# A change to a kernel

A Trainium2 kernel in Tile for eight cores. Each change is traced through the code before it is run; then its result is given, and at the end why.

## The inputs

From the reference program:

~~~python
kernel_name = 'mk_perceiver_d1_seqx_r8_755cec'
~~~

The reference program's inputs, by name, type and shape, before any split over the cores:

~~~text
x: bfloat16 [16, 64, 512]
ctx_4096: bfloat16 [16, 128, 512]
L0_xattn_Wq: bfloat16 [512, 4096]
L0_xattn_Wk: bfloat16 [512, 512]
L0_xattn_Wv: bfloat16 [512, 512]
L0_xattn_Wo: bfloat16 [4096, 512]
L0_attn_wq: bfloat16 [512, 512]
L0_attn_wk: bfloat16 [512, 512]
L0_attn_wv: bfloat16 [512, 512]
L0_attn_wo: bfloat16 [512, 512]
L0_ffn_router_weight: bfloat16 [64, 512]
L0_ffn_router_bias: bfloat16 [64]
L0_ffn_expert_bias: bfloat16 [64, 512]
~~~

## The kernel

This version passes the check below.

~~~python
import numpy as np
import ml_dtypes
import concourse.bass as bass
from concourse import mybir
from concourse.kernels.custom_comms.mesh import tile_mesh_allgather_device
BF = mybir.dt.bfloat16
F32 = mybir.dt.float32
ALU = mybir.AluOpType
ACTF = mybir.ActivationFunctionType
AX = mybir.AxisListType
NEG = -1.0e30
def input_shard_spec():
    return {
        "x": (("core_a", "core_b", "hbm"), None, None),
        "ctx_4096": (("core_a", "core_b", "hbm"), None, None),
    }
def _tables():
    inv = 1.0 / 10000.0 ** (np.arange(0, 16, 2).astype(np.float32) / 16)
    p = np.arange(128)
    t = np.arange(128) % 64
    f = inv[(p % 16) // 2][:, None] * t[None, :].astype(np.float32)
    cos = np.cos(f)
    sin = np.sin(f) * np.where(p % 2 == 0, -1.0, 1.0)[:, None]
    perm = np.zeros((128, 128), np.float32)
    perm[p, p ^ 1] = 1.0
    hm = (p[:, None] // 16 == np.arange(8)[None, :]).astype(np.float32)
    ident = np.eye(128, dtype=np.float32)
    q = np.arange(128) % 64
    k = np.arange(512) % 64
    cmask = np.where(k[None, :] <= q[:, None], 0.0, NEG)
    return np.concatenate([ident, perm, cos, sin, hm, cmask], 1).astype(ml_dtypes.bfloat16)
def kernel(tc, ins, outs):
    nc = tc.nc
    cb_d = nc.inline_tensor(_tables(), name="cbt")
    V, S, T, G = nc.vector, nc.scalar, nc.tensor, nc.gpsimd
    S.preload_act_table_set("natural_log_exp_and_others")
    with (
        tc.sbuf_pool(name="w", bufs=1) as wp,
        tc.sbuf_pool(name="wk", bufs=2) as kp,
        tc.sbuf_pool(name="st", bufs=4) as sp,
        tc.psum_pool(name="psy", bufs=1) as py,
    ):
        x = wp.tile([128, 512], BF, name="x")
        ctx = wp.tile([128, 2, 512], BF, name="ctx")
        idt = wp.tile([128, 128], BF, name="idt")
        cb = wp.tile([128, 904], BF, name="cb")
        wk = wp.tile([128, 4, 512], BF, name="wk")
        wv = wp.tile([128, 4, 512], BF, name="wv")
        wq = [[wp.tile([128, 4, 512], BF, name=f"wq{g}_{i}") for i in range(2)] for g in range(4)]
        wo = [[wp.tile([128, 4, 512], BF, name=f"wo{g}_{i}") for i in range(2)] for g in range(4)]
        wqr = ins["L0_xattn_Wq"].rearrange("(c p) n -> p c n", p=128)
        wor = ins["L0_xattn_Wo"].rearrange("(c p) n -> p c n", p=128)
        r4 = lambda n: ins[n].rearrange("(c p) n -> p c n", p=128)
        ld = nc.sync.dma_start
        ld(out=x[:], in_=ins["x"].rearrange("b s d -> (b s) d"))
        ld(out=idt[:], in_=cb_d[:, 0:128])
        ld(out=ctx[:], in_=ins["ctx_4096"].rearrange("b k d -> k b d"))
        ld(out=wv[:], in_=r4("L0_xattn_Wv"))
        ld(out=wk[:], in_=r4("L0_xattn_Wk"))
        for g in range(4):
            for i in range(2):
                o = g * 1024 + i * 512
                ld(out=wq[g][i][:], in_=wqr[:, :, o:o + 512])
        def ld_wo(g):
            for i in range(2):
                o = g * 8 + i * 4
                ld(out=wo[g][i][:], in_=wor[:, o:o + 4, :])
        ld_wo(0)
        ld_wo(1)
        aw = {}
        for n in ("wk", "wq"):
            aw[n] = wp.tile([128, 4, 512], BF, name="a" + n)
            ld(out=aw[n][:], in_=r4("L0_attn_" + n))
        ld_wo(2)
        ld_wo(3)
        rw = wp.tile([64, 512], BF, name="rw")
        rbB = wp.tile([128, 64], BF, name="rbB")
        eb = wp.tile([64, 512], BF, name="eb")
        ld(out=cb[:], in_=cb_d[:, 128:1032])
        ld(out=rw[:], in_=ins["L0_ffn_router_weight"][:, :])
        for n in ("wv", "wo"):
            aw[n] = wp.tile([128, 4, 512], BF, name="a" + n)
            ld(out=aw[n][:], in_=r4("L0_attn_" + n))
        ld(out=eb[:], in_=ins["L0_ffn_expert_bias"][:, :])
        ld(out=rbB[:], in_=ins["L0_ffn_router_bias"][:].unsqueeze(0).to_broadcast([128, 64]))
        ident = idt[:]
        perm = cb[:, 0:128]
        cosT = cb[:, 128:256]
        sinT = cb[:, 256:384]
        hm = cb[:, 384:392]
        cmask = cb[:, 392:904]
        epsc = wp.tile([128, 1], F32, name="epsc")
        V.memset(epsc[:], 1e-5)
        onep = wp.tile([128, 128], BF, name="onep")
        onem = wp.tile([128, 128], BF, name="onem")
        V.memset(onep[:], 1.0 / 512)
        V.memset(onem[:], -1.0 / 512)
        BUFS = {"a": 2, "s": 3, "pt": 1, "ot": 1, "m": 2, "t": 2, "z": 3}
        cur = [None]
        def bank(tag, shape, dt=F32, bufs=None):
            bufs = BUFS[tag]
            return cur[0].tile(shape, dt, tag=tag, name=tag, bufs=bufs)
        def ln_stats(src):
            st = sp.tile([128, 6], F32, name="bst")
            mv = sp.tile([128, 2], F32, name="mv")
            V.bn_stats(out=st[:], in_=src)
            V.bn_aggr(out=mv[:], in_=st[:])
            rstd = sp.tile([128, 1], F32, name="rstd")
            S.activation(rstd[:], mv[:, 1:2], ACTF.Ln, bias=epsc[:])
            S.activation(rstd[:], rstd[:], ACTF.Exp, scale=-0.5)
            return mv, rstd
        def ln_apply(out, src, mv, rstd):
            V.tensor_scalar(out, src, mv[:, 0:1], rstd[:], op0=ALU.subtract, op1=ALU.mult)
        def transpose4(dst_fn, src, tag="a"):
            pt = bank(tag, [128, 4, 128], BF)
            for c in range(4):
                T.transpose(pt[:, c, :], src[:, c * 128:(c + 1) * 128], ident)
            dst_fn(pt)
        NP = 6
        pbuf = [[wp.tile([128, 256], BF, name=f"pb{b}_{i}") for i in range(NP)] for b in range(2)]
        for i in range(NP):
            G.memset(pbuf[0][i][:, 192:256], 0.0)
            G.memset(pbuf[1][i][:, 0:64], 0.0)
        hsT = wp.tile([128, 4, 384], BF, name="hsT")
        xn = wp.tile([128, 512], BF, name="xn")
        vs = wp.tile([128, 3, 512], BF, name="vs")
        kt = wp.tile([128, 4, 384], BF, name="kt")
        y = py.tile([128, 4, 128], F32, name="y")
        sc = 1.0 / np.sqrt(128.0)
        qts, otss, pbs, ptsd = {}, {}, {}, {}
        pcount = [0, 0]
        def A(g, i):
            if i == 0:
                qts[g] = kp.tile([128, 2, 8, 64], BF, name="qt")
            ps = bank("a", [128, 4, 2, 64], bufs=1)
            for h in range(4):
                for c in range(4):
                    T.matmul(ps[:, h, :, :], wq[g][i][:, c, h * 128:(h + 1) * 128],
                             hsT[:, c, 128:256], start=(c == 0), stop=(c == 3))
            S.activation(qts[g][:, :, i * 4:(i + 1) * 4, :], ps[:].rearrange("p h b s -> p b h s"), ACTF.Copy, scale=sc)
        def B(u):
            g, b = divmod(u, 2)
            lo = 0 if b == 0 else 64
            pbs[u] = []
            for half in range(2):
                ss = bank("s", [128, 2, 192], bufs=4)
                for j in range(2):
                    hp = half * 2 + j
                    T.matmul(ss[:, j, :], qts[g][:, b, 2 * hp:2 * hp + 2, :], kt[:, g, b * 192:(b + 1) * 192], start=True, stop=True)
                nm = sp.tile([128, 2], F32, name="nm")
                V.tensor_reduce(nm[:], ss[:], axis=AX.X, op=ALU.max, negate=True)
                sm = sp.tile([128, 2], F32, name="sm")
                for j in range(2):
                    pb = pbuf[b][pcount[b] % NP]
                    pcount[b] += 1
                    pbs[u].append(pb)
                    S.activation(pb[:, lo:lo + 192], ss[:, j, :], ACTF.Exp, bias=nm[:, j:j + 1], scale=1.0,
                                 accum_out=sm[:, j:j + 1])
                rs = sp.tile([128, 2], F32, name="rs")
                V.reciprocal(rs[:], sm[:])
                for j in range(2):
                    pb = pbs[u][half * 2 + j]
                    V.tensor_scalar(pb[:, lo:lo + 192], pb[:, lo:lo + 192], rs[:, j:j + 1], None, op0=ALU.mult)
        def C(u):
            pt = bank("pt", [128, 2, 4, 128], BF, bufs=1)
            for hp in range(4):
                for blk in range(2):
                    T.transpose(pt[:, blk, hp, :], pbs[u][hp][:, blk * 128:(blk + 1) * 128], ident)
            ptsd[u] = kp.tile([128, 2, 512], BF, name="pts")
            V.tensor_copy(ptsd[u][:], pt[:].rearrange("p k j q -> p k (j q)"))
        def D(u):
            g, b = divmod(u, 2)
            if b == 0:
                otss[g] = kp.tile([128, 8, 2, 64], BF, name="ots")
            ot = bank("ot", [128, 8, 64], bufs=1)
            vi = (0, 1) if b == 0 else (1, 2)
            for blk in range(2):
                T.matmul(ot[:].rearrange("p h s -> p (h s)"), vs[:, vi[blk], g * 128:(g + 1) * 128], ptsd[u][:, blk, :],
                         start=(blk == 0), stop=(blk == 1))
            S.copy(otss[g][:, :, b, :], ot[:])
        def E0():
            for j in range(4):
                T.matmul(y[:, j, :], x[:, j * 128:(j + 1) * 128], ident, start=(j == 0), stop=False, skip_group_check=True)
        def E(g, i, js=range(4)):
            for j in js:
                for h in range(4):
                    T.matmul(y[:, j, :], wo[g][i][:, h, j * 128:(j + 1) * 128], otss[g][:, i * 4 + h, :, :], start=False,
                             stop=(g == 3 and i == 1 and h == 3), skip_group_check=True)
        with tc.psum_pool(name="psa", bufs=1) as pa, tc.manual_schedule(engines={mybir.EngineType.PE}):
            cur[0] = pa
            transpose4(lambda pt: V.tensor_copy(hsT[:, :, 0:128], pt[:]), ctx[:, 0, :], "s")
            transpose4(lambda pt: S.copy(hsT[:, :, 256:384], pt[:]), ctx[:, 1, :], "s")
            mv, rstd = ln_stats(x[:])
            ln_apply(xn[:], x[:], mv, rstd)
            transpose4(lambda pt: V.tensor_copy(hsT[:, :, 128:256], pt[:]), xn[:], "s")
            def VV(t):
                ps = bank("s", [128, 512])
                for c in range(4):
                    T.matmul(ps[:], hsT[:, c, t * 128:(t + 1) * 128], wv[:, c, :], start=(c == 0), stop=(c == 3))
                V.tensor_copy(vs[:, t, :], ps[:])
            VV(0)
            VV(2)
            VV(1)
            for g in range(4):
                ps = bank("s", [128, 512])
                for c in range(4):
                    T.matmul(ps[:, 0:384], wk[:, c, g * 128:(g + 1) * 128], hsT[:, c, :], start=(c == 0), stop=(c == 3))
                S.copy(kt[:, g, :], ps[:, 0:384])
            A(0, 0)
            A(0, 1)
            E0()
            for u in range(8):
                g, b = divmod(u, 2)
                B(u)
                if u >= 1:
                    C(u - 1)
                if g < 3:
                    A(g + 1, b)
                if u >= 3 and u < 6:
                    E((u - 3) // 2, (u - 3) % 2)
                if u == 7:
                    E(1, 1)
                if u >= 1:
                    D(u - 1)
            E(2, 0)
            C(7)
            E(2, 1)
            D(7)
            for j in range(4):
                E(3, 0, [j])
                E(3, 1, [j])
        vbd = wp.tile([128, 2, 16, 34], BF, name="vbd")
        G.memset(vbd[:], 0.0)
        G.memset(vbd[0:64, :, :, 32:33], 1.0)
        G.memset(vbd[64:128, :, :, 33:34], 1.0)
        wsum = {}
        for n in ("wk", "wq"):
            h0 = kp.tile([128, 512], F32, name="h0")
            h1 = kp.tile([128, 512], F32, name="h1")
            wsum[n] = wp.tile([128, 512], BF, name="ws" + n)
            G.tensor_tensor(h0[:], aw[n][:, 0, :], aw[n][:, 1, :], op=ALU.add)
            G.tensor_tensor(h1[:], aw[n][:, 2, :], aw[n][:, 3, :], op=ALU.add)
            G.tensor_tensor(wsum[n][:], h0[:], h1[:], op=ALU.add)
        BUFS.update({"kq": 2, "pm": 1, "s": 2, "pt": 1, "po": 1})
        with tc.psum_pool(name="psb", bufs=1, reuse_waits="tile") as pb_, tc.manual_schedule(engines={mybir.EngineType.PE}):
            cur[0] = pb_
            rst = sp.tile([64, 6], F32, name="rst")
            rmv = sp.tile([64, 2], F32, name="rmv")
            V.bn_stats(out=rst[:], in_=rw[:])
            V.bn_aggr(out=rmv[:], in_=rst[:])
            rwc = wp.tile([64, 512], BF, name="rwc")
            V.tensor_scalar(rwc[:], rw[:], rmv[:, 0:1], None, op0=ALU.subtract)
            rwT = wp.tile([128, 4, 64], BF, name="rwT")
            xT = wp.tile([128, 4, 128], BF, name="xT")
            sq = wp.tile([128, 4, 128], BF, name="sq")
            for j in range(4):
                if j % 2 == 0:
                    V.tensor_copy(xT[:, j, :], y[:, j, :])
                else:
                    S.copy(xT[:, j, :], y[:, j, :])
                V.tensor_tensor(sq[:, j, :], xT[:, j, :], xT[:, j, :], op=ALU.mult)
            kq = [bank("kq", [128, 2, 2, 128]) for _ in range(2)]
            def KQ(c, js, first=False, last=False):
                for i, n in enumerate(("wk", "wq")):
                    for j in js:
                        T.matmul(kq[c // 2][:, c % 2, i, :], aw[n][:, j, c * 128:(c + 1) * 128], xT[:, j, :],
                                 start=(j == 0 and i == 0 and c % 2 == 0), stop=False, skip_group_check=True)
            def KQm(c):
                for i, n in enumerate(("wk", "wq")):
                    T.matmul(kq[c // 2][:, c % 2, i, :], wsum[n][:, c * 128:(c + 1) * 128], nmB[:],
                             start=False, stop=True, skip_group_check=True)
            KQ(0, (0, 1, 2))
            KQ(1, (0, 1, 2))
            st = bank("pm", [128, 2, 128])
            for j in range(4):
                T.matmul(st[:, 0, :], onem[:], xT[:, j, :], start=(j == 0), stop=(j == 3))
            for j in range(4):
                T.matmul(st[:, 1, :], onep[:], sq[:, j, :], start=(j == 0), stop=(j == 3))
            nmB = wp.tile([128, 128], BF, name="nmB")
            S.copy(nmB[:], st[:, 0, :])
            msq = wp.tile([128, 128], F32, name="msq")
            V.tensor_tensor(msq[:], nmB[:], nmB[:], op=ALU.mult)
            var = wp.tile([128, 128], F32, name="var")
            V.tensor_tensor(var[:], st[:, 1, :], msq[:], op=ALU.subtract)
            V.tensor_scalar(var[:], var[:], 0.0, None, op0=ALU.max)
            S.activation(var[:], var[:], ACTF.Ln, bias=epsc[:])
            rsB = wp.tile([128, 128], BF, name="rsB")
            S.activation(rsB[:], var[:], ACTF.Exp, scale=-0.5)
            cosB = wp.tile([128, 128], BF, name="cosB")
            sinB = wp.tile([128, 128], BF, name="sinB")
            V.tensor_tensor(cosB[:], cosT, rsB[:], op=ALU.mult)
            V.tensor_tensor(sinB[:], sinT, rsB[:], op=ALU.mult)
            xs = wp.tile([128, 4, 128], BF, name="xs")
            b4 = lambda a: a.unsqueeze(1).to_broadcast([128, 4, 128])
            G.tensor_tensor(xs[:], xT[:], b4(nmB[:]), op=ALU.add)
            G.tensor_tensor(xs[:], xs[:], b4(rsB[:]), op=ALU.mult)
            KQ(0, (3,))
            KQ(1, (3,))
            KQ(2, range(4))
            KQ(3, range(4))
            rot = wp.tile([128, 4, 2, 128], BF, name="rot")
            ke = wp.tile([128, 4, 2, 8, 64], BF, name="ke")
            raws = [None] * 4
            b2 = lambda a: a.unsqueeze(1).to_broadcast([128, 2, 128])
            def evac_raw(c):
                raws[c] = kp.tile([128, 2, 128], BF, name="raw", bufs=4)
                S.copy(raws[c][:], kq[c // 2][:, c % 2])
            def perm_rope(c):
                pp = bank("pm", [128, 2, 128])
                T.matmul(pp[:].rearrange("p a t -> p (a t)"), perm, raws[c][:].rearrange("p a t -> p (a t)"), start=True, stop=True)
                t1 = kp.tile([128, 2, 128], BF, name="t1")
                t2 = kp.tile([128, 2, 128], BF, name="t2")
                V.tensor_tensor(t1[:], raws[c][:], b2(cosB[:]), op=ALU.mult)
                V.tensor_tensor(t2[:], pp[:], b2(sinB[:]), op=ALU.mult)
                V.tensor_tensor(rot[:, c], t1[:], t2[:], op=ALU.add)
                for b in range(2):
                    G.tensor_tensor(ke[:, c, b], rot[:, c, 0, b * 64:(b + 1) * 64].unsqueeze(1).to_broadcast([128, 8, 64]),
                                    hm.unsqueeze(2).to_broadcast([128, 8, 64]), op=ALU.mult)
            ss, ps_, on = {}, {}, {}
            onT = wp.tile([128, 4, 128], BF, name="onT")
            def M(c):
                ss[c] = bank("s", [128, 8, 64])
                T.matmul(ss[c][:].rearrange("p h k -> p (h k)"), ident, cmask, start=True, stop=False, skip_group_check=True)
            def SC(c):
                for b in range(2):
                    T.matmul(ss[c][b * 64:(b + 1) * 64].rearrange("p h k -> p (h k)"), rot[:, c, 1, b * 64:(b + 1) * 64],
                             ke[:, c, b].rearrange("p h k -> p (h k)"), start=False, stop=False, skip_group_check=True)
            def N(c):
                nm = sp.tile([128, 8], BF, name="nm8")
                V.tensor_reduce(nm[:], ss[c][:], axis=AX.X, op=ALU.max, negate=True)
                T.matmul(ss[c][:], ident, nm[:].unsqueeze(2).to_broadcast([128, 8, 64]), start=False, stop=True, skip_group_check=True)
                p = kp.tile([128, 4, 128], BF, name="p")
                S.activation(p[:].rearrange("p c k -> p (c k)"), ss[c][:].rearrange("p h k -> p (h k)"), ACTF.Exp, scale=0.25)
                ps_[c] = p
            def TP(c):
                pt = bank("pt", [128, 4, 128], BF)
                for r in range(4):
                    T.transpose(pt[:, r, :], ps_[c][:, r, :], ident)
                pT = kp.tile([128, 4, 128], BF, name="pT")
                S.copy(pT[:], pt[:])
                ps_[c] = pT
            def PV(c):
                po = bank("po", [128, 4, 34])
                for r in range(4):
                    for b in range(2):
                        T.matmul(po[b * 64:(b + 1) * 64, r, :], ps_[c][:, r, b * 64:(b + 1) * 64], vbd[:, b, c * 4 + r, :],
                                 start=True, stop=True)
                rs = sp.tile([128, 4, 2], F32, name="rs8")
                V.reciprocal(rs[:], po[:, :, 32:34])
                on[c] = kp.tile([128, 4, 2, 16], BF, name="on")
                V.tensor_tensor(on[c][:], po[:, :, 0:32].rearrange("p c (t d) -> p c t d", t=2),
                                rs[:].unsqueeze(3).to_broadcast([128, 4, 2, 16]), op=ALU.mult)
            def OT(c):
                pt2 = bank("pt", [128, 128], BF)
                T.transpose(pt2[:], on[c][:].rearrange("p c t d -> p (c t d)"), ident)
                V.tensor_copy(onT[:, c, :], pt2[:])
            def R0():
                T.matmul(y[:].rearrange("p j t -> p (j t)"), ident, xT[:].rearrange("p j t -> p (j t)"), start=True, stop=False,
                         skip_group_check=True)
                for j in range(4):
                    T.matmul(x2[:, j * 128:(j + 1) * 128], xT[:, j, :], ident, start=(j == 0), stop=False, skip_group_check=True)
            def W(c):
                T.matmul(x2[:], onT[:, c, :], aw["wo"][:, c, :], start=False, stop=(c == 3), skip_group_check=True)
                for j in range(4):
                    T.matmul(y[:, j, :], aw["wo"][:, c, j * 128:(j + 1) * 128], onT[:, c, :], start=False, stop=(c == 3),
                             skip_group_check=True)
            def VV2():
                ps = bank("kq", [128, 512])
                for j in range(4):
                    T.matmul(ps[:], xs[:, j, :], aw["wv"][:, j, :], start=(j == 0), stop=(j == 3))
                pv = ps[:].rearrange("p (j t d) -> p j t d", t=2, d=16)
                for b in range(2):
                    for t in range(2):
                        S.copy(vbd[t * 64:(t + 1) * 64, b, :, t * 16:(t + 1) * 16], pv[b * 64:(b + 1) * 64, :, t, :])
            for c in range(4):
                KQm(c)
                evac_raw(c)
            pr = bank("pt", [128, 4, 64], BF)
            for c in range(4):
                T.transpose(pr[:, c, :], rwc[:, c * 128:(c + 1) * 128], ident[0:64, 0:64])
            S.copy(rwT[:], pr[:])
            perm_rope(0)
            M(0)
            perm_rope(1)
            M(1)
            SC(0)
            perm_rope(2)
            VV2()
            N(0)
            SC(1)
            perm_rope(3)
            x2 = bank("kq", [128, 512])
            R0()
            N(1)
            TP(0)
            M(2)
            SC(2)
            PV(0)
            TP(1)
            N(2)
            M(3)
            SC(3)
            OT(0)
            PV(1)
            W(0)
            N(3)
            TP(2)
            OT(1)
            PV(2)
            W(1)
            TP(3)
            OT(2)
            PV(3)
            W(2)
            OT(3)
            W(3)
            st6 = sp.tile([128, 6], F32, name="bst")
            mv = sp.tile([128, 2], F32, name="mv")
            V.bn_stats(out=st6[:], in_=x2[:])
            V.bn_aggr(out=mv[:], in_=st6[:])
            rstd = sp.tile([128, 1], F32, name="rstd")
            S.activation(rstd[:], mv[:, 1:2], ACTF.Ln, bias=epsc[:])
            S.activation(rstd[:], rstd[:], ACTF.Exp, scale=-0.5)
            x2T = wp.tile([128, 4, 128], BF, name="x2T")
            for j in range(4):
                S.copy(x2T[:, j, :], y[:, j, :])
            lg = bank("s", [128, 64])
            for j in range(4):
                T.matmul(lg[:], x2T[:, j, :], rwT[:, j, :], start=(j == 0), stop=(j == 3))
            lgn = wp.tile([128, 64], F32, name="lgn")
            V.scalar_tensor_tensor(lgn[:], lg[:], rstd[:], rbB[:], op0=ALU.mult, op1=ALU.add)
            m8 = sp.tile([128, 8], F32, name="m8")
            V.max(out=m8[:], in_=lgn[:])
            nm = sp.tile([128, 1], F32, name="nmr")
            V.tensor_scalar(nm[:], m8[:, 0:1], -1.0, None, op0=ALU.mult)
            e = wp.tile([128, 64], F32, name="e")
            se = sp.tile([128, 1], F32, name="se")
            S.activation(e[:], lgn[:], ACTF.Exp, bias=nm[:], accum_out=se[:])
            rep = wp.tile([128, 64], F32, name="rep")
            V.match_replace(out=rep[:], in_to_replace=m8[:], in_values=lgn[:], imm_value=-3.0e38)
            wd = wp.tile([128, 64], BF, name="wd")
            ws = sp.tile([128, 1], F32, name="ws")
            V.scalar_tensor_tensor(wd[:], rep[:], -3.0e38, e[:], op0=ALU.is_equal, op1=ALU.mult, accum_out=ws[:])
            pw = bank("pt", [64, 128], BF)
            T.transpose(pw[:], wd[:], ident)
            wdT = wp.tile([64, 128], BF, name="wdT")
            V.tensor_copy(wdT[:], pw[:])
            rse = sp.tile([128, 1], F32, name="rse")
            V.reciprocal(rse[:], se[:])
            a = sp.tile([128, 1], F32, name="a")
            V.scalar_tensor_tensor(a[:], ws[:], rse[:], rstd[:], op0=ALU.mult, op1=ALU.mult)
            bb = sp.tile([128, 1], F32, name="bb")
            V.scalar_tensor_tensor(bb[:], mv[:, 0:1], -1.0, a[:], op0=ALU.mult, op1=ALU.mult)
            a1 = sp.tile([128, 1], F32, name="a1")
            V.tensor_scalar(a1[:], a[:], 1.0, None, op0=ALU.add)
            t = wp.tile([128, 512], F32, name="t")
            S.activation(t[:], x2[:], ACTF.Identity, scale=a1[:], bias=bb[:])
            pm = bank("po", [128, 512])
            T.matmul(pm[:], wdT[:], eb[:], start=True, stop=True)
            fin = wp.tile([128, 512], BF, name="fin")
            V.scalar_tensor_tensor(fin[:], pm[:], rse[:], t[:], op0=ALU.mult, op1=ALU.add)
        every = wp.tile([128, 8, 512], BF, name="every")
        tile_mesh_allgather_device(tc, every[:], fin[:], "R p f -> S p R f", replica_groups=[list(range(8))])
        nc.sync.dma_start(out=outs[0].rearrange("(r b) s d -> (b s) r d", r=8), in_=every[:])
~~~

## The check

Each version is built for the chip and then run in the instruction-level simulator with its race detector on. The run must end, and the outputs must be finite and agree with the reference within bounds. A version can fail by a data race, a semaphore race, a deadlock, NaN or inf, wrong values, a read of memory that it has not written, or a refusal by the build. The simulator fills memory that was never written with NaN and refuses most reads of bytes that still belong to an earlier tile. Tile gives a tile its slot at its first write; tiles of one tag take their slots in the order in which the code first writes them, while other ready work may be reordered; a deadlock over slots is found when the kernel is built. The race detector takes semaphore waits and drains, with what follows from them, as order. Queue order serves between TensorE's matmuls and transposes, except in the row-tile case below; on another engine it does not order a compute instruction's write after an earlier compute instruction's read, whatever the distance. It also counts as data races, when nothing orders them, two engines on one PSUM bank and 32-partition quadrant, reads included; two matmuls from different row tiles of one tiling mode into one bank and quadrant; and two Pool instructions in which different Q7 cores both read or both write the same 16 partitions, the cores being counted from each operand's start partition. A wait on an engine's compute instruction covers its earlier compute instructions. Most reads of SBUF or PSUM bytes last written under another tensor's name are refused, padding included.

## Change 1, to the kernel above

~~~diff
--- before.py
+++ after.py
@@ -23,12 +23,12 @@
     sin = np.sin(f) * np.where(p % 2 == 0, -1.0, 1.0)[:, None]
     perm = np.zeros((128, 128), np.float32)
     perm[p, p ^ 1] = 1.0
-    hm = (p[:, None] // 16 == np.arange(8)[None, :]).astype(np.float32)
+    opar = np.concatenate([np.tile((p // 16) % 2 == t, (128, 1)) for t in range(2)], 1).astype(np.float32)
     ident = np.eye(128, dtype=np.float32)
     q = np.arange(128) % 64
     k = np.arange(512) % 64
     cmask = np.where(k[None, :] <= q[:, None], 0.0, NEG)
-    return np.concatenate([ident, perm, cos, sin, hm, cmask], 1).astype(ml_dtypes.bfloat16)
+    return np.concatenate([ident, perm, cos, sin, opar, cmask], 1).astype(ml_dtypes.bfloat16)
 def kernel(tc, ins, outs):
     nc = tc.nc
     cb_d = nc.inline_tensor(_tables(), name="cbt")
@@ -43,7 +43,7 @@
         x = wp.tile([128, 512], BF, name="x")
         ctx = wp.tile([128, 2, 512], BF, name="ctx")
         idt = wp.tile([128, 128], BF, name="idt")
-        cb = wp.tile([128, 904], BF, name="cb")
+        cb = wp.tile([128, 1152], BF, name="cb")
         wk = wp.tile([128, 4, 512], BF, name="wk")
         wv = wp.tile([128, 4, 512], BF, name="wv")
         wq = [[wp.tile([128, 4, 512], BF, name=f"wq{g}_{i}") for i in range(2)] for g in range(4)]
@@ -76,26 +76,27 @@
         rw = wp.tile([64, 512], BF, name="rw")
         rbB = wp.tile([128, 64], BF, name="rbB")
         eb = wp.tile([64, 512], BF, name="eb")
-        ld(out=cb[:], in_=cb_d[:, 128:1032])
+        ld(out=cb[:], in_=cb_d[:, 128:1280])
         ld(out=rw[:], in_=ins["L0_ffn_router_weight"][:, :])
         for n in ("wv", "wo"):
             aw[n] = wp.tile([128, 4, 512], BF, name="a" + n)
-            ld(out=aw[n][:], in_=r4("L0_attn_" + n))
+        ld(out=aw["wv"][:], in_=r4("L0_attn_wv"))
+        for c in range(4):
+            ld(out=aw["wo"][c * 32:(c + 1) * 32, :, :],
+               in_=ins["L0_attn_wo"][c * 128:(c + 1) * 128, :].rearrange("(r q) n -> q r n", q=32))
         ld(out=eb[:], in_=ins["L0_ffn_expert_bias"][:, :])
         ld(out=rbB[:], in_=ins["L0_ffn_router_bias"][:].unsqueeze(0).to_broadcast([128, 64]))
         ident = idt[:]
         perm = cb[:, 0:128]
         cosT = cb[:, 128:256]
         sinT = cb[:, 256:384]
-        hm = cb[:, 384:392]
-        cmask = cb[:, 392:904]
+        opar = cb[:, 384:640]
+        cmask = cb[:, 640:1152]
         epsc = wp.tile([128, 1], F32, name="epsc")
         V.memset(epsc[:], 1e-5)
-        onep = wp.tile([128, 128], BF, name="onep")
         onem = wp.tile([128, 128], BF, name="onem")
-        V.memset(onep[:], 1.0 / 512)
         V.memset(onem[:], -1.0 / 512)
-        BUFS = {"a": 2, "s": 3, "pt": 1, "ot": 1, "m": 2, "t": 2, "z": 3}
+        BUFS = {"a": 1, "s": 3, "pt": 1, "ot": 1, "m": 2, "t": 2, "z": 3}
         cur = [None]
         def bank(tag, shape, dt=F32, bufs=None):
             bufs = BUFS[tag]
@@ -125,7 +126,8 @@
         xn = wp.tile([128, 512], BF, name="xn")
         vs = wp.tile([128, 3, 512], BF, name="vs")
         kt = wp.tile([128, 4, 384], BF, name="kt")
-        y = py.tile([128, 4, 128], F32, name="y")
+        ys = [py.tile([128, 2, 128], F32, name=f"y{i}") for i in range(2)]
+        yj = lambda j: ys[j // 2][:, j % 2, :]
         sc = 1.0 / np.sqrt(128.0)
         qts, otss, pbs, ptsd = {}, {}, {}, {}
         pcount = [0, 0]
@@ -143,7 +145,7 @@
             lo = 0 if b == 0 else 64
             pbs[u] = []
             for half in range(2):
-                ss = bank("s", [128, 2, 192], bufs=4)
+                ss = bank("s", [128, 2, 192])
                 for j in range(2):
                     hp = half * 2 + j
                     T.matmul(ss[:, j, :], qts[g][:, b, 2 * hp:2 * hp + 2, :], kt[:, g, b * 192:(b + 1) * 192], start=True, stop=True)
@@ -180,11 +182,11 @@
             S.copy(otss[g][:, :, b, :], ot[:])
         def E0():
             for j in range(4):
-                T.matmul(y[:, j, :], x[:, j * 128:(j + 1) * 128], ident, start=(j == 0), stop=False, skip_group_check=True)
+                T.matmul(yj(j), x[:, j * 128:(j + 1) * 128], ident, start=(j % 2 == 0), stop=False, skip_group_check=True)
         def E(g, i, js=range(4)):
             for j in js:
                 for h in range(4):
-                    T.matmul(y[:, j, :], wo[g][i][:, h, j * 128:(j + 1) * 128], otss[g][:, i * 4 + h, :, :], start=False,
+                    T.matmul(yj(j), wo[g][i][:, h, j * 128:(j + 1) * 128], otss[g][:, i * 4 + h, :, :], start=False,
                              stop=(g == 3 and i == 1 and h == 3), skip_group_check=True)
         with tc.psum_pool(name="psa", bufs=1) as pa, tc.manual_schedule(engines={mybir.EngineType.PE}):
             cur[0] = pa
@@ -226,22 +228,24 @@
             C(7)
             E(2, 1)
             D(7)
-            for j in range(4):
-                E(3, 0, [j])
-                E(3, 1, [j])
-        vbd = wp.tile([128, 2, 16, 34], BF, name="vbd")
+            for js in ((0, 1), (2, 3)):
+                E(3, 0, js)
+                E(3, 1, js)
+        vbd = wp.tile([128, 2, 16, 32], BF, name="vbd")
         G.memset(vbd[:], 0.0)
-        G.memset(vbd[0:64, :, :, 32:33], 1.0)
-        G.memset(vbd[64:128, :, :, 33:34], 1.0)
+        onesbd = wp.tile([128, 32], BF, name="onesbd")
+        G.memset(onesbd[:], 0.0)
+        G.memset(onesbd[0:64, 0:16], 1.0)
+        G.memset(onesbd[64:128, 16:32], 1.0)
         wsum = {}
-        for n in ("wk", "wq"):
+        for n in ("wk", "wq", "wv"):
             h0 = kp.tile([128, 512], F32, name="h0")
             h1 = kp.tile([128, 512], F32, name="h1")
             wsum[n] = wp.tile([128, 512], BF, name="ws" + n)
             G.tensor_tensor(h0[:], aw[n][:, 0, :], aw[n][:, 1, :], op=ALU.add)
             G.tensor_tensor(h1[:], aw[n][:, 2, :], aw[n][:, 3, :], op=ALU.add)
             G.tensor_tensor(wsum[n][:], h0[:], h1[:], op=ALU.add)
-        BUFS.update({"kq": 2, "pm": 1, "s": 2, "pt": 1, "po": 1})
+        BUFS.update({"kq": 2, "pm": 1, "s": 3, "x2": 1})
         with tc.psum_pool(name="psb", bufs=1, reuse_waits="tile") as pb_, tc.manual_schedule(engines={mybir.EngineType.PE}):
             cur[0] = pb_
             rst = sp.tile([64, 6], F32, name="rst")
@@ -252,178 +256,159 @@
             V.tensor_scalar(rwc[:], rw[:], rmv[:, 0:1], None, op0=ALU.subtract)
             rwT = wp.tile([128, 4, 64], BF, name="rwT")
             xT = wp.tile([128, 4, 128], BF, name="xT")
-            sq = wp.tile([128, 4, 128], BF, name="sq")
+            for h in range(2):
+                S.copy(xT[:, 2 * h:2 * h + 2, :], ys[h][:])
+            kq = {n: bank("kq", [128, 4, 128]) for n in ("wk", "wq")}
+            def KQ(n, cs, js):
+                for c in cs:
+                    for j in js:
+                        T.matmul(kq[n][:, c, :], aw[n][:, j, c * 128:(c + 1) * 128], xT[:, j, :],
+                                 start=(j == 0 and c == 0), stop=False, skip_group_check=True)
+            def KQm(n):
+                for c in range(4):
+                    T.matmul(kq[n][:, c, :], wsum[n][:, c * 128:(c + 1) * 128], nmB[:], start=False, stop=True, skip_group_check=True)
+            KQ("wk", range(4), (0, 1))
+            mb = bank("pm", [128, 128])
             for j in range(4):
-                if j % 2 == 0:
-                    V.tensor_copy(xT[:, j, :], y[:, j, :])
-                else:
-                    S.copy(xT[:, j, :], y[:, j, :])
-                V.tensor_tensor(sq[:, j, :], xT[:, j, :], xT[:, j, :], op=ALU.mult)
-            kq = [bank("kq", [128, 2, 2, 128]) for _ in range(2)]
-            def KQ(c, js, first=False, last=False):
-                for i, n in enumerate(("wk", "wq")):
-                    for j in js:
-                        T.matmul(kq[c // 2][:, c % 2, i, :], aw[n][:, j, c * 128:(c + 1) * 128], xT[:, j, :],
-                                 start=(j == 0 and i == 0 and c % 2 == 0), stop=False, skip_group_check=True)
-            def KQm(c):
-                for i, n in enumerate(("wk", "wq")):
-                    T.matmul(kq[c // 2][:, c % 2, i, :], wsum[n][:, c * 128:(c + 1) * 128], nmB[:],
-                             start=False, stop=True, skip_group_check=True)
-            KQ(0, (0, 1, 2))
-            KQ(1, (0, 1, 2))
-            st = bank("pm", [128, 2, 128])
+                T.matmul(mb[:], onem[:], xT[:, j, :], start=(j == 0), stop=(j == 3))
+            nmB = wp.tile([128, 128], BF, name="nmB")
+            S.copy(nmB[:], mb[:])
+            x2 = bank("x2", [128, 512])
             for j in range(4):
-                T.matmul(st[:, 0, :], onem[:], xT[:, j, :], start=(j == 0), stop=(j == 3))
-            for j in range(4):
-                T.matmul(st[:, 1, :], onep[:], sq[:, j, :], start=(j == 0), stop=(j == 3))
-            nmB = wp.tile([128, 128], BF, name="nmB")
-            S.copy(nmB[:], st[:, 0, :])
-            msq = wp.tile([128, 128], F32, name="msq")
-            V.tensor_tensor(msq[:], nmB[:], nmB[:], op=ALU.mult)
-            var = wp.tile([128, 128], F32, name="var")
-            V.tensor_tensor(var[:], st[:, 1, :], msq[:], op=ALU.subtract)
-            V.tensor_scalar(var[:], var[:], 0.0, None, op0=ALU.max)
-            S.activation(var[:], var[:], ACTF.Ln, bias=epsc[:])
-            rsB = wp.tile([128, 128], BF, name="rsB")
-            S.activation(rsB[:], var[:], ACTF.Exp, scale=-0.5)
-            cosB = wp.tile([128, 128], BF, name="cosB")
-            sinB = wp.tile([128, 128], BF, name="sinB")
-            V.tensor_tensor(cosB[:], cosT, rsB[:], op=ALU.mult)
-            V.tensor_tensor(sinB[:], sinT, rsB[:], op=ALU.mult)
-            xs = wp.tile([128, 4, 128], BF, name="xs")
-            b4 = lambda a: a.unsqueeze(1).to_broadcast([128, 4, 128])
-            G.tensor_tensor(xs[:], xT[:], b4(nmB[:]), op=ALU.add)
-            G.tensor_tensor(xs[:], xs[:], b4(rsB[:]), op=ALU.mult)
-            KQ(0, (3,))
-            KQ(1, (3,))
-            KQ(2, range(4))
-            KQ(3, range(4))
-            rot = wp.tile([128, 4, 2, 128], BF, name="rot")
-            ke = wp.tile([128, 4, 2, 8, 64], BF, name="ke")
-            raws = [None] * 4
+                T.matmul(x2[:, j * 128:(j + 1) * 128], xT[:, j, :], ident, start=(j == 0), stop=False, skip_group_check=True)
+            mv, rstd = ln_stats(x2[:])
+            rs4 = sp.tile([128, 1], F32, name="rs4")
+            G.tensor_scalar(rs4[:], rstd[:], 0.25, None, op0=ALU.mult)
+            drs = wp.tile([128, 128], BF, name="drs")
+            V.tensor_scalar(drs[:], ident, rstd[:], None, op0=ALU.mult)
+            KQ("wk", range(4), (2, 3))
+            KQm("wk")
+            raw = {n: wp.tile([128, 4, 128], BF, name="raw" + n) for n in ("wk", "wq")}
+            rot = {n: wp.tile([128, 4, 128], BF, name="rot" + n) for n in ("wk", "wq")}
+            ke = wp.tile([128, 4, 2, 128], BF, name="ke")
+            rsP = wp.tile([128, 2, 128], BF, name="rsP")
             b2 = lambda a: a.unsqueeze(1).to_broadcast([128, 2, 128])
-            def evac_raw(c):
-                raws[c] = kp.tile([128, 2, 128], BF, name="raw", bufs=4)
-                S.copy(raws[c][:], kq[c // 2][:, c % 2])
-            def perm_rope(c):
-                pp = bank("pm", [128, 2, 128])
-                T.matmul(pp[:].rearrange("p a t -> p (a t)"), perm, raws[c][:].rearrange("p a t -> p (a t)"), start=True, stop=True)
+            def evac_raw(n):
+                for h in range(2):
+                    S.copy(raw[n][:, 2 * h:2 * h + 2, :], kq[n][:, 2 * h:2 * h + 2, :])
+            def perm_rope(n, h, pool, viaact):
+                sl = slice(2 * h, 2 * h + 2)
+                pp = bank("s", [128, 2, 128])
+                T.matmul(pp[:].rearrange("p a t -> p (a t)"), perm, raw[n][:, sl].rearrange("p a t -> p (a t)"), start=True, stop=True)
                 t1 = kp.tile([128, 2, 128], BF, name="t1")
                 t2 = kp.tile([128, 2, 128], BF, name="t2")
-                V.tensor_tensor(t1[:], raws[c][:], b2(cosB[:]), op=ALU.mult)
-                V.tensor_tensor(t2[:], pp[:], b2(sinB[:]), op=ALU.mult)
-                V.tensor_tensor(rot[:, c], t1[:], t2[:], op=ALU.add)
-                for b in range(2):
-                    G.tensor_tensor(ke[:, c, b], rot[:, c, 0, b * 64:(b + 1) * 64].unsqueeze(1).to_broadcast([128, 8, 64]),
-                                    hm.unsqueeze(2).to_broadcast([128, 8, 64]), op=ALU.mult)
-            ss, ps_, on = {}, {}, {}
-            onT = wp.tile([128, 4, 128], BF, name="onT")
-            def M(c):
-                ss[c] = bank("s", [128, 8, 64])
-                T.matmul(ss[c][:].rearrange("p h k -> p (h k)"), ident, cmask, start=True, stop=False, skip_group_check=True)
-            def SC(c):
-                for b in range(2):
-                    T.matmul(ss[c][b * 64:(b + 1) * 64].rearrange("p h k -> p (h k)"), rot[:, c, 1, b * 64:(b + 1) * 64],
-                             ke[:, c, b].rearrange("p h k -> p (h k)"), start=False, stop=False, skip_group_check=True)
-            def N(c):
-                nm = sp.tile([128, 8], BF, name="nm8")
-                V.tensor_reduce(nm[:], ss[c][:], axis=AX.X, op=ALU.max, negate=True)
-                T.matmul(ss[c][:], ident, nm[:].unsqueeze(2).to_broadcast([128, 8, 64]), start=False, stop=True, skip_group_check=True)
-                p = kp.tile([128, 4, 128], BF, name="p")
-                S.activation(p[:].rearrange("p c k -> p (c k)"), ss[c][:].rearrange("p h k -> p (h k)"), ACTF.Exp, scale=0.25)
-                ps_[c] = p
-            def TP(c):
-                pt = bank("pt", [128, 4, 128], BF)
-                for r in range(4):
-                    T.transpose(pt[:, r, :], ps_[c][:, r, :], ident)
-                pT = kp.tile([128, 4, 128], BF, name="pT")
-                S.copy(pT[:], pt[:])
-                ps_[c] = pT
-            def PV(c):
-                po = bank("po", [128, 4, 34])
-                for r in range(4):
-                    for b in range(2):
-                        T.matmul(po[b * 64:(b + 1) * 64, r, :], ps_[c][:, r, b * 64:(b + 1) * 64], vbd[:, b, c * 4 + r, :],
-                                 start=True, stop=True)
-                rs = sp.tile([128, 4, 2], F32, name="rs8")
-                V.reciprocal(rs[:], po[:, :, 32:34])
-                on[c] = kp.tile([128, 4, 2, 16], BF, name="on")
-                V.tensor_tensor(on[c][:], po[:, :, 0:32].rearrange("p c (t d) -> p c t d", t=2),
-                                rs[:].unsqueeze(3).to_broadcast([128, 4, 2, 16]), op=ALU.mult)
-            def OT(c):
-                pt2 = bank("pt", [128, 128], BF)
-                T.transpose(pt2[:], on[c][:].rearrange("p c t d -> p (c t d)"), ident)
-                V.tensor_copy(onT[:, c, :], pt2[:])
-            def R0():
-                T.matmul(y[:].rearrange("p j t -> p (j t)"), ident, xT[:].rearrange("p j t -> p (j t)"), start=True, stop=False,
-                         skip_group_check=True)
-                for j in range(4):
-                    T.matmul(x2[:, j * 128:(j + 1) * 128], xT[:, j, :], ident, start=(j == 0), stop=False, skip_group_check=True)
-            def W(c):
-                T.matmul(x2[:], onT[:, c, :], aw["wo"][:, c, :], start=False, stop=(c == 3), skip_group_check=True)
-                for j in range(4):
-                    T.matmul(y[:, j, :], aw["wo"][:, c, j * 128:(j + 1) * 128], onT[:, c, :], start=False, stop=(c == 3),
-                             skip_group_check=True)
-            def VV2():
-                ps = bank("kq", [128, 512])
-                for j in range(4):
-                    T.matmul(ps[:], xs[:, j, :], aw["wv"][:, j, :], start=(j == 0), stop=(j == 3))
-                pv = ps[:].rearrange("p (j t d) -> p j t d", t=2, d=16)
-                for b in range(2):
-                    for t in range(2):
-                        S.copy(vbd[t * 64:(t + 1) * 64, b, :, t * 16:(t + 1) * 16], pv[b * 64:(b + 1) * 64, :, t, :])
-            for c in range(4):
-                KQm(c)
-                evac_raw(c)
-            pr = bank("pt", [128, 4, 64], BF)
+                (G if pool else V).tensor_tensor(t1[:], raw[n][:, sl], b2(cosT), op=ALU.mult)
+                if viaact:
+                    sw = kp.tile([128, 2, 128], BF, name="sw")
+                    S.copy(sw[:], pp[:])
+                    V.tensor_tensor(t2[:], sw[:], b2(sinT), op=ALU.mult)
+                else:
+                    V.tensor_tensor(t2[:], pp[:], b2(sinT), op=ALU.mult)
+                V.tensor_tensor(rot[n][:, sl], t1[:], t2[:], op=ALU.add)
+            def keys(h):
+                sl = slice(2 * h, 2 * h + 2)
+                V.tensor_tensor(ke[:, sl], rot["wk"][:, sl].unsqueeze(2).to_broadcast([128, 2, 2, 128]),
+                                rsP[:].unsqueeze(1).to_broadcast([128, 2, 2, 128]), op=ALU.mult)
+            evac_raw("wk")
+            KQ("wq", (0, 1), range(4))
+            perm_rope("wk", 0, False, False)
+            KQ("wq", (2, 3), range(4))
+            KQm("wq")
+            evac_raw("wq")
+            perm_rope("wk", 1, False, True)
+            rp = bank("pm", [128, 2, 128])
+            for t in range(2):
+                T.matmul(rp[:, t, :], opar[:, t * 128:(t + 1) * 128], drs[:], start=True, stop=True)
+            S.copy(rsP[:], rp[:])
+            keys(0)
+            pv_ = bank("kq", [128, 512])
+            for j in range(4):
+                T.matmul(pv_[:], xT[:, j, :], aw["wv"][:, j, :], start=(j == 0), stop=False)
+            T.matmul(pv_[:], nmB[:], wsum["wv"][:], start=False, stop=True)
+            perm_rope("wq", 0, True, True)
+            keys(1)
+            perm_rope("wq", 1, True, True)
+            pv = pv_[:].rearrange("p (j t d) -> p j t d", t=2, d=16)
+            for b in range(2):
+                for t in range(2):
+                    S.activation(vbd[t * 64:(t + 1) * 64, b, :, t * 16:(t + 1) * 16], pv[b * 64:(b + 1) * 64, :, t, :],
+                                 ACTF.Copy, scale=rstd[b * 64:(b + 1) * 64, :])
+            pr = bank("pm", [128, 4, 64], BF)
             for c in range(4):
                 T.transpose(pr[:, c, :], rwc[:, c * 128:(c + 1) * 128], ident[0:64, 0:64])
             S.copy(rwT[:], pr[:])
-            perm_rope(0)
+            ss, ps_ = {}, {}
+            onT = wp.tile([128, 4, 128], BF, name="onT")
+            def M(r):
+                ss[r] = bank("s", [128, 8, 64])
+                T.matmul(ss[r][:].rearrange("p h k -> p (h k)"), ident, cmask, start=True, stop=False, skip_group_check=True)
+            def SC(r):
+                for c in range(4):
+                    for b in range(2):
+                        T.matmul(ss[r][b * 64:(b + 1) * 64, 2 * c:2 * c + 2, :], rot["wq"][32 * r:32 * r + 32, c, b * 64:(b + 1) * 64],
+                                 ke[32 * r:32 * r + 32, c, :, b * 64:(b + 1) * 64], start=False, stop=False, skip_group_check=True)
+            def N(r):
+                nm = sp.tile([128, 8], BF, name="nm8")
+                V.tensor_reduce(nm[:], ss[r][:], axis=AX.X, op=ALU.max, negate=True)
+                T.matmul(ss[r][:], ident, nm[:].unsqueeze(2).to_broadcast([128, 8, 64]), start=False, stop=True, skip_group_check=True)
+                p = kp.tile([128, 4, 128], BF, name="p")
+                S.activation(p[:].rearrange("p c k -> p (c k)"), ss[r][:].rearrange("p h k -> p (h k)"), ACTF.Exp, scale=rs4[:])
+                ps_[r] = p
+            def TP(r):
+                pt = bank("kq", [128, 4, 128], BF)
+                for c in range(4):
+                    T.transpose(pt[:, c, :], ps_[r][:, c, :], ident)
+                pT = kp.tile([128, 4, 128], BF, name="pT")
+                S.copy(pT[:], pt[:])
+                ps_[r] = pT
+            def PV(r):
+                po = bank("kq", [128, 2, 128])
+                for c in range(4):
+                    T.matmul(po[c * 32:(c + 1) * 32, 1, :], onesbd[:], ps_[r][:, c, :], start=True, stop=True)
+                    for b in range(2):
+                        T.matmul(po[c * 32:(c + 1) * 32, 0, b * 64:(b + 1) * 64], vbd[:, b, c * 4 + r, :],
+                                 ps_[r][:, c, b * 64:(b + 1) * 64], start=True, stop=True)
+                rs = kp.tile([128, 128], F32, name="rs8")
+                V.reciprocal(rs[:], po[:, 1, :])
+                V.tensor_tensor(onT[:, r, :], po[:, 0, :], rs[:], op=ALU.mult)
+            def R0():
+                for h in range(2):
+                    T.matmul(ys[h][:].rearrange("p j t -> p (j t)"), ident, xT[:, 2 * h:2 * h + 2].rearrange("p j t -> p (j t)"),
+                             start=True, stop=False, skip_group_check=True)
+            def W(r):
+                T.matmul(x2[:], onT[:, r, :], aw["wo"][:, r, :], start=False, stop=(r == 3), skip_group_check=True)
+                for j in range(4):
+                    T.matmul(yj(j), aw["wo"][:, r, j * 128:(j + 1) * 128], onT[:, r, :], start=False, stop=(r == 3),
+                             skip_group_check=True)
             M(0)
-            perm_rope(1)
             M(1)
+            M(2)
             SC(0)
-            perm_rope(2)
-            VV2()
+            SC(1)
+            SC(2)
             N(0)
-            SC(1)
-            perm_rope(3)
-            x2 = bank("kq", [128, 512])
             R0()
+            M(3)
             N(1)
+            SC(3)
             TP(0)
-            M(2)
-            SC(2)
+            N(2)
             PV(0)
             TP(1)
-            N(2)
-            M(3)
-            SC(3)
-            OT(0)
+            N(3)
             PV(1)
             W(0)
-            N(3)
             TP(2)
-            OT(1)
             PV(2)
             W(1)
             TP(3)
-            OT(2)
+            W(2)
             PV(3)
-            W(2)
-            OT(3)
             W(3)
-            st6 = sp.tile([128, 6], F32, name="bst")
-            mv = sp.tile([128, 2], F32, name="mv")
-            V.bn_stats(out=st6[:], in_=x2[:])
-            V.bn_aggr(out=mv[:], in_=st6[:])
-            rstd = sp.tile([128, 1], F32, name="rstd")
-            S.activation(rstd[:], mv[:, 1:2], ACTF.Ln, bias=epsc[:])
-            S.activation(rstd[:], rstd[:], ACTF.Exp, scale=-0.5)
+            mv, rstd = ln_stats(x2[:])
             x2T = wp.tile([128, 4, 128], BF, name="x2T")
-            for j in range(4):
-                S.copy(x2T[:, j, :], y[:, j, :])
+            for h in range(2):
+                S.copy(x2T[:, 2 * h:2 * h + 2, :], ys[h][:])
             lg = bank("s", [128, 64])
             for j in range(4):
                 T.matmul(lg[:], x2T[:, j, :], rwT[:, j, :], start=(j == 0), stop=(j == 3))
@@ -438,27 +423,26 @@
             S.activation(e[:], lgn[:], ACTF.Exp, bias=nm[:], accum_out=se[:])
             rep = wp.tile([128, 64], F32, name="rep")
             V.match_replace(out=rep[:], in_to_replace=m8[:], in_values=lgn[:], imm_value=-3.0e38)
+            nb = sp.tile([128, 1], F32, name="nb")
+            V.scalar_tensor_tensor(nb[:], mv[:, 0:1], -1.0, rstd[:], op0=ALU.mult, op1=ALU.mult)
+            xc = wp.tile([128, 512], BF, name="xc")
+            S.activation(xc[:], x2[:], ACTF.Identity, scale=rstd[:], bias=nb[:])
             wd = wp.tile([128, 64], BF, name="wd")
             ws = sp.tile([128, 1], F32, name="ws")
             V.scalar_tensor_tensor(wd[:], rep[:], -3.0e38, e[:], op0=ALU.is_equal, op1=ALU.mult, accum_out=ws[:])
-            pw = bank("pt", [64, 128], BF)
-            T.transpose(pw[:], wd[:], ident)
+            rse = sp.tile([128, 1], F32, name="rse")
+            V.reciprocal(rse[:], se[:])
+            dse = wp.tile([128, 128], BF, name="dse")
+            V.tensor_scalar(dse[:], ident, rse[:], None, op0=ALU.mult)
+            pw = bank("pm", [64, 128])
+            T.matmul(pw[:], wd[:], dse[:], start=True, stop=True)
             wdT = wp.tile([64, 128], BF, name="wdT")
             V.tensor_copy(wdT[:], pw[:])
-            rse = sp.tile([128, 1], F32, name="rse")
-            V.reciprocal(rse[:], se[:])
-            a = sp.tile([128, 1], F32, name="a")
-            V.scalar_tensor_tensor(a[:], ws[:], rse[:], rstd[:], op0=ALU.mult, op1=ALU.mult)
-            bb = sp.tile([128, 1], F32, name="bb")
-            V.scalar_tensor_tensor(bb[:], mv[:, 0:1], -1.0, a[:], op0=ALU.mult, op1=ALU.mult)
-            a1 = sp.tile([128, 1], F32, name="a1")
-            V.tensor_scalar(a1[:], a[:], 1.0, None, op0=ALU.add)
-            t = wp.tile([128, 512], F32, name="t")
-            S.activation(t[:], x2[:], ACTF.Identity, scale=a1[:], bias=bb[:])
-            pm = bank("po", [128, 512])
-            T.matmul(pm[:], wdT[:], eb[:], start=True, stop=True)
+            wsn = sp.tile([128, 1], F32, name="wsn")
+            V.tensor_tensor(wsn[:], ws[:], rse[:], op=ALU.mult)
+            T.matmul(x2[:], wdT[:], eb[:], start=False, stop=True, skip_group_check=True)
             fin = wp.tile([128, 512], BF, name="fin")
-            V.scalar_tensor_tensor(fin[:], pm[:], rse[:], t[:], op0=ALU.mult, op1=ALU.add)
+            V.scalar_tensor_tensor(fin[:], xc[:], wsn[:], x2[:], op0=ALU.mult, op1=ALU.add)
         every = wp.tile([128, 8, 512], BF, name="every")
         tile_mesh_allgather_device(tc, every[:], fin[:], "R p f -> S p R f", replica_groups=[list(range(8))])
         nc.sync.dma_start(out=outs[0].rearrange("(r b) s d -> (b s) r d", r=8), in_=every[:])
~~~

### Trace

1. Hunks in order.
- Tables: `hm` (8 columns) becomes `opar` (256). The table is 128+128+128+128+256+512 = 1280 wide.
- `cb` grows from 904 to 1152 columns; its load takes `128:1280`.
- `aw["wo"]` is loaded by four DMAs, 32 partitions each, rows regrouped as `(r q)`.
- `onep` goes; `BUFS["a"]` drops from 2 to 1.
- `y` (one tile) becomes `ys`, two PSUM tiles `y0`, `y1` of [128, 2, 128] F32; `E0`/`E` write through `yj`.
- `B` drops an ignored `bufs=4`; the last E loop takes column pairs.
- `vbd` narrows to 32 columns; `onesbd` is new; `wsum` gains "wv".
- Second phase tags become `{"kq": 2, "pm": 1, "s": 3, "x2": 1}`; attention is regrouped by r, with row-tiled score matmuls and rstd folded in later.
- Router tail: `dse` in the transposing matmul, expert output accumulated into `x2`, new `xc`, `nb`, `wsn`.

2. Table slices. `cb` starts at table column 128, so perm 0:128, cos 128:256, sin 256:384, `opar = cb[:, 384:640]`, `cmask = cb[:, 640:1152]`. These meet exactly. `np.tile((p // 16) % 2 == t, (128, 1))` is 128x128, two side by side 256. Widths agree.

3. `aw["wo"]`. For block c, destination partitions 32c..32c+31 receive row c*128 + r*32 + q at [32c+q, r]. `PV` writes `po[c * 32:(c + 1) * 32, 0, ...]` with 32 channels of pair c*4+r, so onT[32c+q, r] is channel c*128+r*32+q. `W(r)` contracts matching rows. Four transfers cover partitions 0 to 127, so nothing is left unwritten.

4. First-phase PSUM. The Trainium skill gives 8 banks of 2 KiB per partition, and a PSUM tile is padded to one bank. Earlier code: `y` 1, then a 2, s 3, pt 1, ot 1 = 7, total 8. Now: `y0`, `y1` have separate names and `bufs=1`, so 2 banks; a 1, s 3, pt 1, ot 1 = 6. Total 8. The cut of "a" pays for the second y bank.

5. Does one slot for "a" deadlock? `A(0,0)` is read by `S.activation(qts...)`, which waits only on PE work already issued; `A(0,1)` then takes the slot. For `A(g+1, b)`, the earlier user has likewise been consumed by ScalarE with no later PE dependency. No cycle.

6. `E0` flags: `start=(j % 2 == 0)`. j=0 clears y0's bank, j=1 overwrites its own columns there, j=2 clears y1's bank, j=3 follows. With separate banks, the later `start=False` E matmuls add correctly. This rests on y0 and y1 not sharing a bank, and the padding gives that.

7. Second-phase PSUM. `py` encloses both phases, and `ys` is used there: `S.copy(xT..., ys[h][:])`, `R0`, `W`, and `x2T`. Thus its 2 banks stay held. The psb tags:
- kq: 2 slots. `kq["wk"]` and `kq["wq"]` are [128, 4, 128] F32 = 2048 bytes each, two full banks.
- pm: 1 slot (`mb`, `rp`, `pr`, `pw`).
- s: 3 slots. `perm_rope` uses [128, 2, 128], `M` uses [128, 8, 64] F32 = 2048 bytes; M(0), M(1), M(2) are live together before N(0).
- x2: 1 slot, [128, 512] F32 = 2048 bytes.
Sum 2+1+3+1 = 7. With 2 for `ys`, 9 banks, or 18 KiB per partition against 16 KiB.

8. Could a tag need fewer than its count? "pt" and "po" remain out of use: `TP` and `PV` both ask for `bank("kq", ...)`, and neither old tag appears in psb. Stale BUFS entries such as "a" and "ot" reserve nothing, since no tile is requested with them there. The passing code's own sum is kq 2, pm 1, s 2, pt 1, po 1 = 7 plus `y` 1 = 8, exactly the memory. The change still has 7 in psb but a second y bank. All three s slots are truly needed by M(0), M(1), M(2), with both y tiles kept for the second phase, so liveness gives no relief through those tags.

9. Could the two y tiles share one bank, each being 1024 bytes? The padding to one bank per tile says no, and two live tiles never share a bank. Under sharing, j=2 in `E0` would clear y0's written bits, so y0 would lose its x term; that reading would not yield a pass either.

10. Could psa's space serve? It is closed before psb opens, so its 6 banks return. 6 are free and 7 are asked for. The shortfall is one bank.

11. Row tiles in `SC`. K is partitions 32r..32r+31, so tile row r; each `ss[r]` holds only row tile r's products, beside full-array matmuls from `M` and `N` in another mode. SC(0), SC(1), SC(2) target three separate tiles. M(3) reuses ss[0]'s slot after N(0)'s exp reads it. No two row tiles of one mode meet in a bank without a wait between them.

12. Score arithmetic. ke[p, c, t, k] is rotated wk times `rsP`; `rsP[p, t, q]` sums opar[k, t*128+p]*drs[k, q], leaving the parity mask times rstd[q]. The query side takes `rs4` = 0.25*rstd as the exp scale, positive, applied after the max. Heads 8c+2r+t go to ss columns 2c+t. Consistent.

13. `x2` is read by `ln_stats` while its group is open; the hardware allows a synchronised read of a partial sum, and the matmuls into `x2` all carry `skip_group_check=True`. `W` and the expert matmul use `start=False` on set bits, so they add. `xc` is read from x2 before the expert addition in program order, and Tile holds the write behind that read. The final wsn*xc + x2 matches residual plus weighted normalisation plus bias.

14. Operands: `G.tensor_scalar(rs4...)` and the GpSimd `t1` product stay in SBUF; `b2(cosT)` is SBUF. `S.activation` into vbd uses a scale on the input's partitions. New SBUF is small: 496 bytes for cb, 1 KiB for "wv" sums, with `xs`, `sq` and others removed.

15. Weighing: the dataflow closes throughout, but step 7's bank total exceeds PSUM by one on every schedule, before anything can run. The forecast is a build refusal for lack of PSUM space in the second pool.

Verdict before the run: the build refuses it (chance of passing: 4 in 100).

### Result

The version was refused by the build.

~~~text
ValueError: Not enough space for pool "psb" with 14 kb per partition, max_allocated=0 in MemoryType.PSUM. There was 6 banks left
Pool allocated at kernel.py:280
~~~

## Trying a fix

Steps 7 and 10 found this: pool "psb" asks for 14 kb, seven 2 KiB banks, while `y0` and `y1` leave 6 banks. One slot must go; the short-lived `pm` tiles can rotate through the three `s` slots, keeping the split `ys` and the three live score tiles.

~~~diff
--- before.py
+++ after.py
@@ -246,5 +246,5 @@
             G.tensor_tensor(h1[:], aw[n][:, 2, :], aw[n][:, 3, :], op=ALU.add)
             G.tensor_tensor(wsum[n][:], h0[:], h1[:], op=ALU.add)
-        BUFS.update({"kq": 2, "pm": 1, "s": 3, "x2": 1})
+        BUFS.update({"kq": 2, "s": 3, "x2": 1})
         with tc.psum_pool(name="psb", bufs=1, reuse_waits="tile") as pb_, tc.manual_schedule(engines={mybir.EngineType.PE}):
             cur[0] = pb_
@@ -269,5 +269,5 @@
                     T.matmul(kq[n][:, c, :], wsum[n][:, c * 128:(c + 1) * 128], nmB[:], start=False, stop=True, skip_group_check=True)
             KQ("wk", range(4), (0, 1))
-            mb = bank("pm", [128, 128])
+            mb = bank("s", [128, 128])
             for j in range(4):
                 T.matmul(mb[:], onem[:], xT[:, j, :], start=(j == 0), stop=(j == 3))
@@ -317,5 +317,5 @@
             evac_raw("wq")
             perm_rope("wk", 1, False, True)
-            rp = bank("pm", [128, 2, 128])
+            rp = bank("s", [128, 2, 128])
             for t in range(2):
                 T.matmul(rp[:, t, :], opar[:, t * 128:(t + 1) * 128], drs[:], start=True, stop=True)
@@ -334,5 +334,5 @@
                     S.activation(vbd[t * 64:(t + 1) * 64, b, :, t * 16:(t + 1) * 16], pv[b * 64:(b + 1) * 64, :, t, :],
                                  ACTF.Copy, scale=rstd[b * 64:(b + 1) * 64, :])
-            pr = bank("pm", [128, 4, 64], BF)
+            pr = bank("s", [128, 4, 64], BF)
             for c in range(4):
                 T.transpose(pr[:, c, :], rwc[:, c * 128:(c + 1) * 128], ident[0:64, 0:64])
@@ -435,5 +435,5 @@
             dse = wp.tile([128, 128], BF, name="dse")
             V.tensor_scalar(dse[:], ident, rse[:], None, op0=ALU.mult)
-            pw = bank("pm", [64, 128])
+            pw = bank("s", [64, 128])
             T.matmul(pw[:], wd[:], dse[:], start=True, stop=True)
             wdT = wp.tile([64, 128], BF, name="wdT")
~~~

The pool now needs kq 2, s 3 and x2 1, exactly the 6 banks left. `mb`, `rp`, `pr` and `pw` are each read by ScalarE or VectorE without any later TensorE work, so their slots free again before M(0), M(1) and M(2) need all three; no slot cycle appears. The remaining risk is a second fault that the refusal hid, in the row-tiled scores, the reads of the open `x2` group or the numbers. Chance of passing: 80 in 100.

The patched version passed the check.

The run confirms that six banks suffice and that no slot deadlock or hidden second fault stood behind the refusal; the patched version was not run on a chip. It cures the shortage, giving up the separate slot: M(0) to M(2) now wait for the reader of `pr` as well as for those of rotary tiles. "One slot must go" is too strong, since one joined `y` bank also fits, and `pw` is written after M(3), not before M(0).

## Why change 1 failed

PSUM has 8 banks per partition, and each PSUM tile takes whole banks, so `ys` holds two for its two half-bank tiles. "psy" encloses both phases, so every inner pool has to fit in what remains. Before the change the single `y` kept one bank, which left 7, exactly the sum of the second pool's tags.

On a chip. The build refuses this version, so no program exists and nothing reaches a chip.

The trace in hindsight. Step 7 decided it, and step 10 restates it as 6 free against 7 asked for. Step 4's 2+6 = 8 for the first phase agrees with the refusal coming only at psb. Step 9's doubt, whether the two 1024-byte tiles could share a bank, is settled by "There was 6 banks left". Step 8 holds for the "s" tag: M(0), M(1) and M(2) need its three slots, and the patched version keeps them. Steps 11 to 13 found no second fault, and the patched version's pass agrees.

To carry over. When a change splits a PSUM tile in a pool that stays open across phases, count banks rather than bytes for each later pool, since each half still takes whole banks: add the banks that the outer pool holds to the banks of the slots of every tag the inner pool uses and compare with 8.
